# A change to a kernel

A Trainium2 kernel in raw Bass. Each change is traced through the code before it is run; then its result is given, and at the end why.

## The inputs

From the reference program:

~~~python
kernel_name = 'mk_audio_tower_d1_tok_aud1d512_r4_7c423b'
~~~

The reference program's inputs, by name, type and shape:

~~~text
x: float32 [64, 20000]
L0_attn_W_slow: float32 [2576, 128]
L0_attn_W_out: float32 [128, 512]
L0_attn_ln_gamma: float32 [128]
L0_attn_ln_beta: float32 [128]
L0_ffn_gate_w: float32 [8, 128]
L0_ffn_gate_b: float32 [8]
L0_ffn_sw1: float32 [2, 512, 128]
L0_ffn_sb1: float32 [2, 512]
L0_ffn_sw2: float32 [2, 128, 512]
L0_ffn_sb2: float32 [2, 128]
L0_ffn_rw1: float32 [8, 512, 128]
L0_ffn_rb1: float32 [8, 512]
L0_ffn_rw2: float32 [8, 128, 512]
L0_ffn_rb2: float32 [8, 128]
~~~

## The kernel

This version passes the check below. Parts that the changes do not touch are left out, as marked.

~~~python
from contextlib import ExitStack
import concourse.bass as bass
import numpy as np
from concourse import mybir
F32 = mybir.dt.float32
ALU = mybir.AluOpType
ACT = mybir.ActivationFunctionType
AX_X = mybir.AxisListType.X
P = 128
S, NF = 64, 158
LEN = 20000
HOP = 128
IN = 128
H, D = 8, 64
HD = H * D
NE, NSH, F = 8, 2, 512
EXPERTS = NE + NSH
FC = F // P
TILES = 80
REAL_TILES = NF // 2
FRAMES = 2 * TILES
UNITS = 4
GROUP = 16
PAIRS = FRAMES // GROUP // 2
PT = GROUP
POOL_SHARE = 12
HEAD_STEPS = 8
TURN0, ROUND, KEYS, LAST, TEMP, NORMED, READOUT, RING_USES = 0, 4, 28, 31, 35, 37, 38, 39
OWN_USES = RING_USES - 4
M_USE = (0, 1, 3, 5)
T_USE = (2, 4, 6, 7)
KEY, SCORE, VALUE, STATE = range(4)
PARTS = [(kind, t, g) for t in range(S) for kind in (KEY, SCORE, VALUE, STATE) for g in range(2)]
def part_weight(kind, t):
    return (1.0, 1.0, 1.0, 6.0)[kind] + (t + 1) * ((0.35, 1.0, 0.35, 1.0)[kind] if t >= 8 else 1.0) * 0.6
PART_START = np.cumsum([0.0] + [part_weight(kind, t) for kind, t, _ in PARTS])
TILE_0_END = PART_START[8 * HEAD_STEPS]
def position(k, f):
    if k == 0:
        return TILE_0_END * max(0.0, (f - LOAD_PART) / (1 - LOAD_PART))
    return TILE_0_END + (PART_START[-1] - TILE_0_END) * (k - 1 + f) / (PT - 1)
def parts_between(k, f, until):
    if k is None:
        return []
    a, b = position(k, f), position(k, until)
    return [p for p, start in zip(PARTS, PART_START) if a - 1e-6 <= start < b - 1e-6]
# ... lines 47 to 62 stand in the diff
PROJ = 5 * HD + 2 * H
def tiles_and_recurrence(nc, frames_d, mdct_d, wslow_d, gamma_d, beta_d, masks_d, res_d, rk_d, u_d, z_d, h_d):
    with ExitStack() as ctx:
        def sb(name, shape):
            return ctx.enter_context(nc.sbuf_tensor(name, shape, F32))
        def ps(name, shape):
            return ctx.enter_context(nc.psum_tensor(name, shape, F32))
        def sem(name):
            return ctx.enter_context(nc.semaphore(name))
        wslow = sb("wslow", [P, PROJ])
        mdct = sb("mdct", [P, 2, IN])
        gamma = sb("gamma", [P, 1])
        beta = sb("beta", [P, 1])
        masks = sb("masks", [P, 3, P])
        ident, mask_strict, mask_causal = masks[:, 0, :], masks[:, 1, :], masks[:, 2, :]
        minus_half = sb("minus_half", [P, 1])
        frames = sb("frames", [P, 3 * S])
        stats = sb("stats", [P, 2, 6])
        meanvar = sb("meanvar", [P, 2, 2])
        vareps = sb("vareps", [P, 2])
        rstd = sb("rstd", [P, 2])
        x1 = sb("x1", [P, IN])
        res = sb("res", [P, IN])
        normed = sb("normed", [P, IN])
        normedT = sb("normedT", [P, P])
        bexp = sb("bexp", [P, 2 * H])
        bexp1 = sb("bexp1", [P, 2 * H])
        rate = sb("rate", [P, 2 * H])
        rowmax = sb("rowmax", [P, 3, H])
        rowsum = sb("rowsum", [P, 3, H])
        rowinv = sb("rowinv", [P, 3, H])
        expd = sb("expd", [P, 3, HD])
        soft = sb("soft", [P, 3, HD])
        values = sb("values", [P, 2, HD])
        kqT = sb("kqT", [P, H // 2, 2, P])
        rkT = sb("rkT", [P, H // 2, P])
        PW = [sb(f"PW{u}", [P, 4, P]) for u in range(UNITS)]
        Q = [sb(f"Q{u}", [P, 4, P]) for u in range(UNITS)]
        X = [sb(f"X{n}", [P, H, D]) for n in range(2)]
        T16 = [sb(f"T16{n}", [P, H, D]) for n in range(2)]
        AT = sb("AT", [P, H, P])
        zrow = sb("zrow", [P, HD])
        K = [sb(f"K{g}", [P, S, D]) for g in range(2)]
        U = [sb(f"U{g}", [P, S, D]) for g in range(2)]
        Z = [sb(f"Z{g}", [P, S, D]) for g in range(2)]
        prod = [sb(f"prod{g}", [P, S, D]) for g in range(2)]
        expo = [sb(f"expo{g}", [P, D]) for g in range(2)]
        shifted = [sb(f"shifted{g}", [P, D]) for g in range(2)]
        scores = [sb(f"scores{g}", [P, S]) for g in range(2)]
        read = [sb(f"read{g}", [P, D]) for g in range(2)]
        hmax = [sb(f"hmax{g}", [P, 1]) for g in range(2)]
        esum = [sb(f"esum{g}", [P, 1]) for g in range(2)]
        einv = [sb(f"einv{g}", [P, 1]) for g in range(2)]
        ab = [ps(f"ab{n}", [P, 512]) for n in range(3)]
        ring = [ps(f"ring{n}", [P, 512]) for n in range(3)]
# ... lines 118 to 139 left out
        shifted_ok = sem("shifted_ok")
# ... lines 141 to 177 left out
        def exists(i, use):
            if not isinstance(i, int):
# ... lines 180 to 182 left out
        def ring_taker(i, use):
            use -= 3
            while True:
                if use < 0:
                    i, use = i - 1, use + RING_USES
                if isinstance(i, int) and i < -2:
# ... lines 189 to 216 left out
        def _(sp):
            def load_frames(j):
                if not (isinstance(j, int) and j == 0):
# ... lines 220 to 247 left out
            def load_pair(x):
                for s in (rk_out, u_out, z_out):
                    sp.wait_ge(s, 32 * PT * (x + 1))
                    sp.sem_inc(held, 1)
                if not (isinstance(x, int) and x == 0):
                    for g in range(2):
                        sp.wait_ge(read_ok[g], S * x)
                        sp.sem_inc(held, 1)
                    sp.wait_ge(h_out, 32 * PT * x)
                    sp.sem_inc(held, 1)
                for c, (t, n) in enumerate(((0, HEAD_STEPS), (HEAD_STEPS, S - HEAD_STEPS))):
                    for g in range(2):
                        for sbuf, dram in ((K, rk_d), (U, u_d), (Z, z_d)):
                            sp.dma_start(sbuf[g][:, t:t + n, :].rearrange("p t d -> p (t d)"),
                                         chains(dram, x, g, t, n)).then_inc(loaded[c], 16)
            def store_h(x, k):
                done, before = STEPS_DONE[k], STEPS_DONE[k - 1] if k else 0
                for g in range(2):
                    sp.wait_ge(h_ok[g], S * x + done)
                    sp.sem_inc(held, 1)
                    if done < S:
                        sp.wait_ge(hshift_ok[g], (S - 1) * x + done)
                        sp.sem_inc(held, 1)
                    sp.dma_start(chains(h_d, x, g, before, done - before),
                                 Z[g][:, before:done, :].rearrange("p t d -> p (t d)")).then_inc(h_out, 16)
            def body(i, rest, ln, x, k):
                if ln is not None:
                    load_frames(ln)
                if rest is not None:
                    store_rk(rest)
                if ln is not None:
                    store_res(ln)
                sp.wait_ge(x_ok, 12 * i + 12)
                sp.sem_inc(held, 1)
                for w in range(2):
                    sp.dma_start(per_chain(u_d, i, w), X[1][w * S:(w + 1) * S, :, :]).then_inc(u_out, 16)
                sp.wait_ge(ring_read, OWN_USES * (i + 1))
                sp.sem_inc(held, 1)
                for w in range(2):
                    sp.dma_start(per_chain(z_d, i, w), zrow[w * S:(w + 1) * S, :]
                                 .rearrange("p (h d) -> p h d", h=H)).then_inc(z_out, 16)
                if k is not None:
                    store_h(x, k)
            schedule(sp, prologue, body, load_pair, store_h)
            sp.wait_ge(res_out, 16 * TILES)
            sp.wait_ge(rk_out, 32 * TILES)
            sp.wait_ge(u_out, 32 * TILES)
            sp.wait_ge(z_out, 32 * TILES)
            sp.wait_ge(h_out, 32 * PT * PAIRS)
        @block.tensor
        def _(pe):
            def project(j, name, slot):
                c = COL[name]
                n = 2 * H if name == "b" else HD
                pe.matmul(ab[slot][:, 0:n], normedT[:], wslow[:, c:c + n], start=True, stop=True)\
                    .then_inc(proj_full, 1)
# ... lines 304 to 313 stand in the diff
            def turn_normed(j):
                pe.wait_ge(normed_ok, j + 1)
                bank = take_ring(j - 2, NORMED)
                pe.transpose(bank[:, 0:P], normed[:], ident).then_inc(normed_full, 1)
            def project_bkq(j):
                pe.wait_ge(normedT_ok, j + 1)
                if isinstance(j, int) and j == 0:
                    pe.wait_ge(res_ok, 1)
                else:
                    pe.wait_ge(masked_ok, 6 * (j - 1) + 4)
                project(j, "b", 1)
                project(j, "k", 2)
                project(j, "q", 0)
            def project_rk_v(j):
                pe.wait_ge(bexp_ok, j + 1)
                project(j, "rk", 1)
                pe.wait_ge(shifted_ok, 3 * j + 1)
                project(j, "v", 2)
            def project_rv(j):
                pe.wait_ge(shifted_ok, 3 * j + 2)
                project(j, "rv", 0)
            def turn_keys(j):
                for n in range(3):
                    pe.wait_ge(soft_ok, 3 * j + n + 1)
                    bank = take_ring(j - 1, KEYS + n)
                    for c in range(H // 2):
                        last = pe.transpose(bank[:, c * P:(c + 1) * P], soft[:, n, c * P:(c + 1) * P], ident)
                    last.then_inc(keys_full, 1)
            def take_ring(i, use):
                before = ring_taker(i, use)
                if before:
                    pe.wait_ge(*before)
                return ring[use % 3]
            def gram(slot, lhs, rhs, odd):
                rows = slice(odd * D, odd * D + D)
                for c in range(H // 2):
                    last = pe.matmul(ab[slot][:, c * P:(c + 1) * P], lhs[rows, c, :], rhs[rows, c, :],
                                     start=True, stop=True)
                last.then_inc(gram_full, 1)
            def causal_grams(j, odd):
                if odd == 0:
                    if isinstance(j, int) and j == TILES - 1:
                        pe.wait_ge(masked_ok, 6 * j + 2)
                    else:
                        pe.wait_ge(values_ok, 2 * (j + 1) + 1)
                else:
                    if isinstance(j, int) and j == TILES - 1:
                        pe.wait_ge(masked_ok, 6 * j + 3)
                    else:
                        pe.wait_ge(values_ok, 2 * (j + 1) + 2)
                gram((2, 0)[odd], kqT[:, :, 0, :], kqT[:, :, 1, :], odd)
            def strict_grams(j, system):
                first = isinstance(j, int) and j == 0
                pe.wait_ge(turned_ok, 3 * j + (1, 3)[system])
                if system == 0:
                    if first:
                        pe.wait_ge(res_ok, 2)
                        pe.wait_ge(values_ok, 1)
                    else:
                        if not (isinstance(j, int) and j == TILES - 1):
# ... lines 374 to 386 left out
            def start_x(j):
                pe.wait_ge(values_ok, 2 * j + 2)
                if not (isinstance(j, int) and j == 0):
# ... lines 390 to 397 left out
            def product(i, level, u):
                use = ROUND + 8 * level + M_USE[u] if level < 3 else LAST + u
                q_use = TURN0 + u if level == 0 else ROUND + 8 * (level - 1) + T_USE[u]
                pe.wait_ge(ring_read, OWN_USES * i + own(q_use) + 1)
                if level:
                    pe.wait_ge(x_ok, 12 * i + 2 * (level - 1) + u // 2 + 1)
                bank = take_ring(i, use)
                for n in range(4):
                    h = 4 * (u % 2) + n
                    o = bank[:, n * P:(n + 1) * P]
                    rhs = X[u // 2][:, h, :] if level else values[:, u // 2, h * D:(h + 1) * D]
                    mm = add_power(u, n, rhs, False)
                    if level < 3:
# ... lines 411 to 417 left out
            def turn_power(i, level, u):
                if level == -1:
                    pe.wait_ge(masked_ok, 6 * i + 2 * (u // 2) + 2)
                    use = TURN0 + u
                else:
                    pe.wait_ge(ring_read, OWN_USES * i + own(ROUND + 8 * level + M_USE[u]) + 1)
                    use = ROUND + 8 * level + T_USE[u]
# ... lines 425 to 455 left out
            def round_(i, level):
                product(i, level, 0)
                product(i, level, 1)
                turn_power(i, level, 0)
                product(i, level, 2)
                turn_power(i, level, 1)
                product(i, level, 3)
                turn_power(i, level, 2)
                turn_power(i, level, 3)
# ... lines 465 to 477 left out
            def body(i, rest, ln, x, k):
                for u in range(UNITS):
                    turn_power(i, -1, u)
                if rest is not None:
                    project_bkq(rest)
                round_(i, 0)
                if rest is not None:
                    project_rk_v(rest)
                round_(i, 1)
                if rest is not None:
                    project_rv(rest)
                if ln is not None:
                    frame_products(ln)
                causal_grams(i, 0)
                round_(i, 2)
                causal_grams(i, 1)
                if rest is not None:
                    turn_keys(rest)
                for u in range(UNITS):
# ... lines 497 to 499 left out
                if rest is not None:
                    strict_grams(rest, 0)
                for n in range(2):
                    finish_x(i, 5, n)
                if rest is not None:
                    strict_grams(rest, 1)
                if ln is not None:
                    turn_normed(ln)
# ... lines 508 to 510 left out
                if rest is not None:
                    start_x(rest)
            schedule(pe, prologue, body, lambda x: None, lambda x, k: None)
        @block.vector
        def _(dve):
# ... lines 516 to 522 left out
            def norm1_stats(j):
                dve.wait_ge(mdct_full, j + 1)
                norm_stats(j, 0, ab[1][:, 0:IN])
            def norm1(j):
                dve.wait_ge(rstd_ok, 2 * j + 1)
                dve.tensor_scalar(x1[:], ab[1][:, 0:IN], meanvar[:, 0, 0:1], rstd[:, 0:1], ALU.subtract, ALU.mult)\
                    .then_inc(x1_ok, 1)
                dve.wait_ge(x1_ok, j + 1)
                if not (isinstance(j, int) and j == 0):
                    dve.wait_ge(res_out, 16 * j)
                dve.tensor_tensor(res[:], ab[1][:, 0:IN], x1[:], ALU.add).then_inc(res_ok, 1)
                norm_stats(j, 1, x1[:])
            def norm2(j):
                dve.wait_ge(rstd_ok, 2 * j + 2)
                dve.tensor_scalar(normed[:], x1[:], meanvar[:, 1, 0:1], rstd[:, 1:2], ALU.subtract, ALU.mult)\
                    .then_inc(normed_ok, 1)
            def rates(j):
                dve.wait_ge(bexp_ok, j + 1)
                dve.tensor_scalar(bexp1[:], bexp[:], 1.0, None, ALU.add).then_inc(bexp1_ok, 1)
                dve.wait_ge(bexp1_ok, j + 1)
                dve.reciprocal(rate[:], bexp1[:]).then_inc(rate_ok, 1)
            def shift(j, n):
                src = ab[(2, 0, 1)[n]][:, 0:HD].rearrange("p (h d) -> p h d", h=H)
                dve.wait_ge(proj_full, 6 * j + (2, 3, 4)[n])
                dve.tensor_reduce(rowmax[:, n, :], src, AX_X, ALU.max).then_inc(rowmax_ok, 1)
                dve.wait_ge(rowmax_ok, 3 * j + n + 1)
                if not (isinstance(j, int) and j == 0):
                    dve.wait_ge(soft_ok, 3 * (j - 1) + n + 1)
                dve.tensor_tensor(expd[:, n, :].rearrange("p (h d) -> p h d", h=H), src,
                                  rowmax[:, n, :].unsqueeze(2).to_broadcast([P, H, D]), ALU.subtract)\
                    .then_inc(shifted_ok, 1)
            def scale_values(j, n):
                dve.wait_ge(proj_full, 6 * j + 5 + n)
                if n == 0:
                    dve.wait_ge(rate_ok, j + 1)
                    if not (isinstance(j, int) and j == 0):
                        dve.wait_ge(x_full, 12 * j - 10)
                dve.tensor_tensor(values[:, n, :].rearrange("p (h d) -> p h d", h=H),
                                  ab[(2, 0)[n]][:, 0:HD].rearrange("p (h d) -> p h d", h=H),
                                  rate[:, n * H:(n + 1) * H].unsqueeze(2).to_broadcast([P, H, D]), ALU.mult)\
                    .then_inc(values_ok, 1)
            def sums(j, n):
                dve.wait_ge(exp_ok, 3 * j + n + 1)
                dve.tensor_reduce(rowsum[:, n, :], expd[:, n, :].rearrange("p (h d) -> p h d", h=H), AX_X, ALU.add)\
                    .then_inc(rowsum_ok, 1)
                dve.wait_ge(rowsum_ok, 3 * j + n + 1)
                dve.reciprocal(rowinv[:, n, :], rowsum[:, n, :]).then_inc(rowinv_ok, 1)
            def mask_strict_grams(j, use):
                system, odd = use // 2, use % 2
                bank = ab[(1, 2, 0, 1)[use]]
                dve.wait_ge(gram_full, 6 * j + use + 1)
                for c in range(H // 2):
                    h = 2 * c + odd
                    last = dve.scalar_tensor_tensor(out=PW[2 * system + h // 4][:, h % 4, :],
                                                    in0=bank[:, c * P:(c + 1) * P],
                                                    scalar=rate[:, system * H + h:system * H + h + 1],
                                                    in1=mask_strict, op0=ALU.mult, op1=ALU.mult)
                last.then_inc(masked_ok, 1)
            def mask_causal_grams(j, odd):
                dve.wait_ge(gram_full, 6 * j + 4 + odd + 1)
                if not (isinstance(j, int) and j == 0):
                    dve.wait_ge(ring_full, OWN_USES * j)
                dve.tensor_tensor(AT[:].rearrange("p (n b) c -> p b n c", b=2)[:, odd, :, :],
                                  ab[(2, 0)[odd]][:].rearrange("p (n c) -> p n c", c=P),
                                  mask_causal.unsqueeze(1).to_broadcast([P, H // 2, P]), ALU.mult)\
                    .then_inc(masked_ok, 1)
# ... lines 589 to 595 left out
                    dve.wait_ge(start_ok[g], x + 1)
                else:
                    dve.wait_ge(hexp_ok[g], (S - 1) * x + t)
                    dve.reciprocal(einv[g][:], esum[g][:]).then_inc(einv_ok[g], 1)
                dve.tensor_tensor(prod[g][:, m:n, :], K[g][:, m:n, :],
                                  expo[g][:].unsqueeze(1).to_broadcast([P, n - m, D]), ALU.mult)\
                    .then_inc(kprod_ok[g], 1)
            def key_scores(x, t, g):
                n, m = t + 1, pool_rows(t)
                dve.wait_ge(kprod_ok[g], S * x + t + 1)
                if m:
                    dve.wait_ge(kprod_pool[g], POOL_STEPS * x + t - POOL_FIRST + 1)
                dve.tensor_reduce(scores[g][:, 0:n], prod[g][:, 0:n, :], AX_X, ALU.add).then_inc(score_ok[g], 1)
            def value_products(x, t, g):
                n, m = t + 1, pool_rows(t)
                dve.wait_ge(score_ok[g], S * x + t + 1)
                dve.tensor_tensor(prod[g][:, m:n, :], U[g][:, m:n, :], scores[g][:, m:n].unsqueeze(2)
                                  .to_broadcast([P, n - m, D]), ALU.mult).then_inc(uprod_ok[g], 1)
            def state(x, t, g):
                n, m = t + 1, pool_rows(t)
                dve.wait_ge(uprod_ok[g], S * x + t + 1)
                if m:
                    dve.wait_ge(uprod_pool[g], POOL_STEPS * x + t - POOL_FIRST + 1)
                dve.tensor_reduce(read[g][:], prod[g][:, 0:n, :].rearrange("p s d -> p d s"), AX_X, ALU.add)\
                    .then_inc(read_ok[g], 1)
                dve.wait_ge(read_ok[g], S * x + t + 1)
                if t:
                    dve.wait_ge(einv_ok[g], (S - 1) * x + t)
                dve.scalar_tensor_tensor(out=Z[g][:, t, :], in0=read[g][:], scalar=einv[g][:], in1=Z[g][:, t, :],
                                         op0=ALU.mult, op1=ALU.add).then_inc(h_ok[g], 1)
                if t < S - 1:
                    dve.wait_ge(h_ok[g], S * x + t + 1)
                    dve.tensor_reduce(hmax[g][:], Z[g][:, t, :], AX_X, ALU.max).then_inc(hmax_ok[g], 1)
                    dve.wait_ge(hmax_ok[g], (S - 1) * x + t + 1)
                    dve.tensor_scalar(shifted[g][:], Z[g][:, t, :], hmax[g][:], None, ALU.subtract)\
                        .then_inc(hshift_ok[g], 1)
            def recur(x, k, f, until):
                for kind, t, g in parts_between(k, f, until):
                    (key_products, key_scores, value_products, state)[kind](x, t, g)
            def prologue():
                dve.memset(minus_half[:], -0.5).then_inc(half_set, 1)
                dve.wait_ge(consts_in, 16 * 5)
                norm1_stats(0)
                norm1(0)
                norm2(0)
                rates(0)
                for n in range(3):
                    shift(0, n)
                for n in range(2):
                    scale_values(0, n)
                for n in range(3):
                    sums(0, n)
                norm1_stats(1)
                norm1(1)
                norm2(1)
# ... lines 651 to 672 stand in the diff
        @block.scalar
        def _(act):
            def scale_normedT(j):
                act.wait_ge(normed_full, j + 1)
                if not (isinstance(j, int) and j == 0):
                    act.wait_ge(proj_full, 6 * j)
                act.activation(normedT[:], ring[NORMED % 3][:, 0:P], ACT.Identity, bias=beta[:], scale=gamma[:])\
                    .then_inc(normedT_ok, 1)
            def exp_rates(j):
                act.wait_ge(proj_full, 6 * j + 1)
                act.activation(bexp[:], ab[1][:, 0:2 * H], ACT.Exp, scale=-1.0).then_inc(bexp_ok, 1)
            def exp_rows(j, n):
                act.wait_ge(shifted_ok, 3 * j + n + 1)
                act.activation(expd[:, n, :], expd[:, n, :], ACT.Exp).then_inc(exp_ok, 1)
            def copy_turned(j):
                if not (isinstance(j, int) and j == 0):
                    act.wait_ge(gram_full, 6 * j)
                for n in range(3):
                    act.wait_ge(keys_full, 3 * j + n + 1)
                    dst = kqT[:, :, n, :] if n < 2 else rkT[:]
                    act.copy(dst, ring[(KEYS + n) % 3][:].rearrange("p (c t) -> p c t", c=H // 2))\
                        .then_inc(turned_ok, 1)
            def copy_power(i, level, u):
                use = ROUND + 8 * level + M_USE[u] if level < 3 else LAST + u
                act.wait_ge(ring_full, OWN_USES * i + own(use) + 1)
                dst = PW[u] if level < 3 else Q[u]
                act.copy(dst[:].rearrange("p n c -> p (n c)"), ring[use % 3][:]).then_inc(ring_read, 1)
            def copy_q(i, level, u):
                use = TURN0 + u if level == -1 else ROUND + 8 * level + T_USE[u]
                act.wait_ge(ring_full, OWN_USES * i + own(use) + 1)
                act.copy(Q[u][:].rearrange("p n c -> p (n c)"), ring[use % 3][:]).then_inc(ring_read, 1)
            def copy_x(i, stage, s):
                act.wait_ge(x_full, 12 * i + 2 * stage + s + 1)
                if s == 1 and stage == 0 and not (isinstance(i, int) and i == 0):
                    act.wait_ge(u_out, 32 * i)
                act.copy(X[s][:], xps[s][:]).then_inc(x_ok, 1)
            def copy_temp(i, s):
                act.wait_ge(ring_full, OWN_USES * i + own(TEMP + s) + 1)
                act.copy(T16[s][:].rearrange("p h d -> p (h d)"), ring[(TEMP + s) % 3][:]).then_inc(ring_read, 1)
            def copy_z(i):
                if not (isinstance(i, int) and i == 0):
                    act.wait_ge(z_out, 32 * i)
                act.wait_ge(ring_full, OWN_USES * (i + 1))
                act.copy(zrow[:], ring[READOUT % 3][:]).then_inc(ring_read, 1)
            def exp_state(x, t, g):
                act.wait_ge(hshift_ok[g], (S - 1) * x + t + 1)
                act.activation(expo[g][:], shifted[g][:], ACT.Exp, accum_out=esum[g][:]).then_inc(hexp_ok[g], 1)
            def recur(x, k, f, until):
                for kind, t, g in parts_between(k, f, until):
                    if kind == STATE and t < S - 1:
                        exp_state(x, t, g)
            def prologue():
                act.wait_ge(consts_in, 16 * 5)
                scale_normedT(0)
                exp_rates(0)
                for n in range(3):
# ... lines 729 to 757 stand in the diff
        @block.gpsimd
        def _(pool):
            def rstd_of(j, n):
                pool.wait_ge(vareps_ok, 2 * j + n + 1)
                pool.tensor_tensor(rstd[:, n:n + 1], vareps[:, n:n + 1], minus_half[:], ALU.pow).then_inc(rstd_ok, 1)
            def normalise(j, n):
                if n == 0 and not (isinstance(j, int) and j == 0):
                    pool.wait_ge(turned_ok, 3 * j)
                    pool.wait_ge(rk_out, 32 * j)
                pool.wait_ge(rowinv_ok, 3 * j + n + 1)
                pool.tensor_tensor(soft[:, n, :].rearrange("p (h d) -> p h d", h=H),
                                   expd[:, n, :].rearrange("p (h d) -> p h d", h=H),
                                   rowinv[:, n, :].unsqueeze(2).to_broadcast([P, H, D]), ALU.mult)\
                    .then_inc(soft_ok, 1)
            def key_products(x, t, g):
                m = pool_rows(t)
                if t == POOL_FIRST:
                    pool.wait_ge(loaded[1], 96 * (x + 1))
                pool.wait_ge(hexp_ok[g], (S - 1) * x + t)
                pool.tensor_tensor(prod[g][:, 0:m, :], K[g][:, 0:m, :],
                                   expo[g][:].unsqueeze(1).to_broadcast([P, m, D]), ALU.mult)\
                    .then_inc(kprod_pool[g], 1)
            def value_products(x, t, g):
                m = pool_rows(t)
                pool.wait_ge(score_ok[g], S * x + t + 1)
                pool.tensor_tensor(prod[g][:, 0:m, :], U[g][:, 0:m, :], scores[g][:, 0:m].unsqueeze(2)
                                   .to_broadcast([P, m, D]), ALU.mult).then_inc(uprod_pool[g], 1)
            def recur(x, k, f, until):
                for kind, t, g in parts_between(k, f, until):
                    if kind in (KEY, VALUE) and pool_rows(t):
                        (key_products if kind == KEY else value_products)(x, t, g)
            def prologue():
                pool.wait_ge(half_set, 1)
                rstd_of(0, 0)
                rstd_of(0, 1)
                for n in range(3):
                    normalise(0, n)
# ... lines 795 to 812 stand in the diff
def feed_forward(nc, h_d, res_d, wout_d, gatew_d, gateb_d, w1_d, b1_d, w2_d, b2_d, ident_d, out):
    with ExitStack() as ctx:
        def sb(name, shape):
            return ctx.enter_context(nc.sbuf_tensor(name, shape, F32))
        def ps(name, shape):
            return ctx.enter_context(nc.psum_tensor(name, shape, F32))
        def sem(name):
            return ctx.enter_context(nc.semaphore(name))
        T = BATCH * P
        N = TILES // BATCH
        ident = sb("ident3", [P, P])
        wout = sb("wout", [P, HD // P, IN])
        gatew = sb("gatew", [P, NE])
        gateb = sb("gateb", [P, NE])
        w1 = sb("w1", [P, EXPERTS, F])
        b1 = sb("b1", [P, EXPERTS * FC])
        w2 = sb("w2", [P, EXPERTS, FC, IN])
        b2 = sb("b2", [EXPERTS, IN])
        minus_half = sb("minus_half3", [P, BATCH])
        hs = sb("hs", [P, BATCH, HD])
        hsT = sb("hsT", [P, 2, HD // P, P])
        res = sb("res3", [P, BATCH, IN])
        acc = sb("acc", [P, BATCH, IN])
        stats = sb("stats3", [P, BATCH, 6])
        meanvar = sb("meanvar3", [P, BATCH, 2])
        vareps = sb("vareps3", [P, BATCH])
        rstd = sb("rstd3", [P, BATCH])
        x2 = sb("x2", [P, BATCH, IN])
        x2T = sb("x2T", [P, T])
        logit = sb("logit", [P, BATCH, NE])
        lmax = sb("lmax", [P, BATCH])
        lsum = sb("lsum", [P, BATCH])
        linv = sb("linv", [P, BATCH])
        lexp = sb("lexp", [P, BATCH, NE])
        prob = sb("prob", [P, BATCH, NE])
        top = sb("top", [P, BATCH, 8])
        above = sb("above", [P, BATCH, NE])
        equal = sb("equal", [P, BATCH, NE])
        rank = [sb(f"rank{n}", [P, BATCH, NE]) for n in range(3)]
        nabove = sb("nabove", [P, BATCH])
        room = sb("room", [P, BATCH, NE])
        chosen = sb("chosen", [P, BATCH, NE])
        cw = sb("cw", [P, BATCH, EXPERTS])
        cwT = sb("cwT", [EXPERTS, BATCH, P])
        hid = [sb(f"hid{n}", [P, FC, T]) for n in range(2)]
        tp = [ps(f"tp{n}", [P, 512]) for n in range(2)]
        op = ps("op", [P, 512])
        up = [ps(f"up{n}", [P, 512]) for n in range(3)]
        dn = [ps(f"dn{n}", [P, 512]) for n in range(2)]
        held = sem("held3")
        weights_in = sem("weights_in")
        consts_ok = sem("consts_ok")
        hs_in = sem("hs_in")
        res_in = sem("res_in")
        hsp_full = sem("hsp_full")
        hsT_ok = sem("hsT_ok")
# ... lines 869 to 900 left out
        def _(sp):
            def load(i):
                if not (isinstance(i, int) and i == 0):
# ... lines 904 to 915 left out
            def store(i):
                last = isinstance(i, int) and i == N - 1
# ... lines 918 to 923 left out
            for n, (t, d) in enumerate(weights):
# ... lines 925 to 935 left out
        def _(pe):
            def body(i):
                first = isinstance(i, int) and i == 0
# ... lines 939 to 977 left out
            def project(i, k):
# ... lines 979 to 981 left out
                elif not (isinstance(i, int) and i == 0):
# ... lines 983 to 987 left out
            def expert_up(i, e):
                for f in range(FC):
# ... lines 990 to 993 left out
                    elif not (isinstance(i, int) and i == 0):
# ... lines 995 to 997 left out
            def expert_down(i, e):
# ... lines 999 to 1001 left out
                elif not (isinstance(i, int) and i == 0):
# ... lines 1003 to 1041 left out
        def _(dve):
            def body(i):
                first = isinstance(i, int) and i == 0
# ... lines 1045 to 1076 left out
            def route(i):
# ... lines 1078 to 1103 left out
                for n, step in enumerate((1, 2, 4)):
                    dve.tensor_copy(rank[n][:, :, 0:step], src[:, :, 0:step])
                    dve.tensor_tensor(rank[n][:, :, step:NE], src[:, :, step:NE], src[:, :, 0:NE - step],
# ... lines 1107 to 1153 left out
def kernel(x, L0_attn_W_slow, L0_attn_W_out, L0_attn_ln_gamma, L0_attn_ln_beta, L0_ffn_gate_w, L0_ffn_gate_b,
# ... lines 1155 to 1180 left out
    named, args = {}, []
    for name, a in arrays.items():
        a = np.ascontiguousarray(a)
        named[f"in_{name}"] = a
        args.append(nc.dram_tensor(f"in_{name}", a.shape, mybir.dt.from_np(a.dtype), kind="ExternalInput").ap())
    args.append(nc.dram_tensor("out_0", (S, NF, IN), F32, kind="ExternalOutput").ap())
    audio_tower(nc, *args)
    r = run_bass_kernel_spmd(nc, [named], core_ids=[0])
    return r.results[0]["out_0"]
~~~

## The check

Each version is built for the chip and then run in the instruction-level simulator with its race detector on. The run must end, and the outputs must be finite and agree with the reference within bounds. A version can fail by a data race, a semaphore race, a deadlock, NaN or inf, wrong values, a read of memory that it has not written, or a refusal by the build. The simulator fills memory that was never written with NaN and refuses most reads of bytes that still belong to an earlier tile. The race detector takes semaphore waits and drains, with what follows from them, as order. Queue order serves between TensorE's matmuls and transposes, except in the row-tile case below; on another engine it does not order a compute instruction's write after an earlier compute instruction's read, whatever the distance. It also counts as data races, when nothing orders them, two engines on one PSUM bank and 32-partition quadrant, reads included; two matmuls from different row tiles of one tiling mode into one bank and quadrant; and two Pool instructions in which different Q7 cores both read or both write the same 16 partitions, the cores being counted from each operand's start partition. A wait on an engine's compute instruction covers its earlier compute instructions. Most reads of SBUF or PSUM bytes last written under another tensor's name are refused, padding included.

## Change 1, to the kernel above

~~~diff
--- before.py
+++ after.py
@@ -47,16 +47,6 @@
 LOAD_PART = 0.25
 STEPS_DONE = [sum(1 for p, start in zip(PARTS, PART_START) if p[0] == STATE and p[2] == 1
                   and start < position(k, 1.0) - 1e-6) for k in range(PT)]
-AT_RATES = 0.12
-AT_SHIFT = (0.14, 0.18, 0.32)
-AT_VALUES = (0.36, 0.52)
-AT_SUMS = (0.40, 0.42, 0.46)
-AT_CAUSAL = (0.60, 0.68)
-AT_NORM = (0.54, 0.58, 0.62)
-AT_STRICT = (0.86, 0.88, 0.92, 0.95)
-AT_SOFT = (0.42, 0.46, 0.50)
-AT_RSTD = (0.56, 0.60)
-AT_ACT = (0.14, 0.28, 0.32, 0.46, 0.62, 0.80, 0.90)
 BATCH = 4
 EPS = 1e-5
 COL = {"k": 0, "q": HD, "rk": 2 * HD, "v": 3 * HD, "rv": 4 * HD, "b": 5 * HD}
@@ -304,10 +294,7 @@
             def frame_products(j):
                 pe.wait_ge(frames_in, 16 * (j + 1))
                 if not (isinstance(j, int) and j == 0):
-                    if isinstance(j, int) and j == 1:
-                        pe.wait_ge(shifted_ok, 3)
-                    else:
-                        pe.wait_ge(shifted_ok, 3 * (j - 1) + 3)
+                    pe.wait_ge(shifted_ok, 3 * j)
                 pe.matmul(ab[1][:, 0:IN], frames[:, 0:P], mdct[:, 0, :], start=True, stop=False)
                 pe.matmul(ab[1][:, 0:IN], frames[:, S:S + P], mdct[:, 1, :], start=False, stop=True)\
                     .then_inc(mdct_full, 1)
@@ -651,22 +638,53 @@
                 for use in range(4):
                     mask_strict_grams(0, use)
             def body(i, rest, ln, x, k):
-                steps = []
-                if rest is not None:
-                    steps += [(AT_RATES, rates, rest)]
-                    steps += [(AT_SHIFT[n], shift, rest, n) for n in range(3)]
-                    steps += [(AT_VALUES[n], scale_values, rest, n) for n in range(2)]
-                    steps += [(AT_SUMS[n], sums, rest, n) for n in range(3)]
-                    steps += [(AT_STRICT[n], mask_strict_grams, rest, n) for n in range(4)]
-                steps += [(AT_CAUSAL[n], mask_causal_grams, i, n) for n in range(2)]
+                recur(x, k, 0.00, 0.08)
+                if rest is not None:
+                    rates(rest)
+                    shift(rest, 0)
+                recur(x, k, 0.08, 0.13)
+                if rest is not None:
+                    shift(rest, 1)
+                recur(x, k, 0.13, 0.21)
+                if rest is not None:
+                    sums(rest, 0)
+                recur(x, k, 0.21, 0.28)
+                if rest is not None:
+                    shift(rest, 2)
+                    scale_values(rest, 0)
+                recur(x, k, 0.28, 0.34)
+                if rest is not None:
+                    sums(rest, 1)
+                recur(x, k, 0.34, 0.43)
+                if rest is not None:
+                    sums(rest, 2)
+                    scale_values(rest, 1)
+                recur(x, k, 0.43, 0.47)
                 if ln is not None:
-                    steps += [(AT_NORM[0], norm1_stats, ln), (AT_NORM[1], norm1, ln), (AT_NORM[2], norm2, ln)]
-                at = 0.0
-                for f, step, *args in sorted(steps, key=lambda a: a[0]):
-                    recur(x, k, at, f)
-                    step(*args)
-                    at = f
-                recur(x, k, at, 1.0)
+                    norm1_stats(ln)
+                recur(x, k, 0.47, 0.52)
+                mask_causal_grams(i, 0)
+                recur(x, k, 0.52, 0.58)
+                if ln is not None:
+                    norm1(ln)
+                recur(x, k, 0.58, 0.63)
+                mask_causal_grams(i, 1)
+                recur(x, k, 0.63, 0.70)
+                if ln is not None:
+                    norm2(ln)
+                recur(x, k, 0.70, 0.83)
+                if rest is not None:
+                    mask_strict_grams(rest, 0)
+                recur(x, k, 0.83, 0.86)
+                if rest is not None:
+                    mask_strict_grams(rest, 1)
+                recur(x, k, 0.86, 0.92)
+                if rest is not None:
+                    mask_strict_grams(rest, 2)
+                recur(x, k, 0.92, 0.95)
+                if rest is not None:
+                    mask_strict_grams(rest, 3)
+                recur(x, k, 0.95, 1.00)
             def alone(x, k):
                 recur(x, k, 0.0, 1.0)
             schedule(dve, prologue, body, lambda x: None, alone)
@@ -729,29 +747,77 @@
                     exp_rows(0, n)
                 copy_turned(0)
                 scale_normedT(1)
-            def round_(level):
-                return [(copy_power, level, 0), (copy_power, level, 1), (copy_x, level, 0), (copy_q, level, 0),
-                        (copy_power, level, 2), (copy_q, level, 1), (copy_power, level, 3), (copy_x, level, 1),
-                        (copy_q, level, 2), (copy_q, level, 3)]
+            def round_(i, level, x, k, f, until):
+                def meanwhile(n):
+                    recur(x, k, f + (until - f) * n / 10, f + (until - f) * (n + 1) / 10)
+                copy_power(i, level, 0)
+                meanwhile(0)
+                copy_power(i, level, 1)
+                meanwhile(1)
+                copy_x(i, level, 0)
+                meanwhile(2)
+                copy_q(i, level, 0)
+                meanwhile(3)
+                copy_power(i, level, 2)
+                meanwhile(4)
+                copy_q(i, level, 1)
+                meanwhile(5)
+                copy_power(i, level, 3)
+                meanwhile(6)
+                copy_x(i, level, 1)
+                meanwhile(7)
+                copy_q(i, level, 2)
+                meanwhile(8)
+                copy_q(i, level, 3)
+                meanwhile(9)
             def body(i, rest, ln, x, k):
-                at = 0.0
-                for until, steps in (
-                        (AT_ACT[0], [(copy_q, -1, u) for u in range(UNITS)] + [(exp_rates,), (exp_rows, 0)]),
-                        (AT_ACT[1], round_(0)),
-                        (AT_ACT[2], [(exp_rows, 1), (exp_rows, 2)]),
-                        (AT_ACT[3], round_(1)),
-                        (AT_ACT[4], round_(2)),
-                        (AT_ACT[5], [(copy_turned,), (copy_power, 3, 0), (copy_power, 3, 1), (copy_x, 3, 0),
-                                     (copy_power, 3, 2), (copy_power, 3, 3), (copy_x, 3, 1)]),
-                        (AT_ACT[6], [(copy_x, 4, 0), (copy_x, 4, 1), (copy_temp, 0), (copy_temp, 1)]),
-                        (1.0, [(scale_normedT,), (copy_x, 5, 0), (copy_x, 5, 1), (copy_z,)])):
-                    for n, (step, *args) in enumerate(steps):
-                        tile = rest if step in (exp_rates, exp_rows, copy_turned) else ln if step == scale_normedT else i
-                        if tile is not None:
-                            step(tile, *args)
-                        f = at + (until - at) * (n + 1) / len(steps)
-                        recur(x, k, at + (until - at) * n / len(steps), f)
-                    at = until
+                copy_q(i, -1, 0)
+                copy_q(i, -1, 1)
+                recur(x, k, 0.00, 0.04)
+                copy_q(i, -1, 2)
+                copy_q(i, -1, 3)
+                recur(x, k, 0.04, 0.06)
+                if rest is not None:
+                    exp_rates(rest)
+                recur(x, k, 0.06, 0.10)
+                if rest is not None:
+                    exp_rows(rest, 0)
+                round_(i, 0, x, k, 0.10, 0.24)
+                if rest is not None:
+                    exp_rows(rest, 1)
+                round_(i, 1, x, k, 0.24, 0.42)
+                if rest is not None:
+                    exp_rows(rest, 2)
+                round_(i, 2, x, k, 0.42, 0.61)
+                if rest is not None:
+                    copy_turned(rest)
+                recur(x, k, 0.61, 0.64)
+                copy_power(i, 3, 0)
+                recur(x, k, 0.64, 0.67)
+                copy_power(i, 3, 1)
+                copy_x(i, 3, 0)
+                recur(x, k, 0.67, 0.70)
+                copy_power(i, 3, 2)
+                recur(x, k, 0.70, 0.73)
+                copy_power(i, 3, 3)
+                copy_x(i, 3, 1)
+                recur(x, k, 0.73, 0.76)
+                copy_x(i, 4, 0)
+                recur(x, k, 0.76, 0.79)
+                copy_x(i, 4, 1)
+                recur(x, k, 0.79, 0.84)
+                copy_temp(i, 0)
+                recur(x, k, 0.84, 0.87)
+                copy_temp(i, 1)
+                recur(x, k, 0.87, 0.91)
+                if ln is not None:
+                    scale_normedT(ln)
+                recur(x, k, 0.91, 0.94)
+                copy_x(i, 5, 0)
+                recur(x, k, 0.94, 0.97)
+                copy_x(i, 5, 1)
+                copy_z(i)
+                recur(x, k, 0.97, 1.00)
             def alone(x, k):
                 recur(x, k, 0.0, 1.0)
             schedule(act, prologue, body, lambda x: None, alone)
@@ -795,18 +861,22 @@
                 rstd_of(1, 0)
                 rstd_of(1, 1)
             def body(i, rest, ln, x, k):
-                at = 0.0
-                for n in range(3):
-                    if rest is not None:
-                        recur(x, k, at, AT_SOFT[n])
-                        normalise(rest, n)
-                        at = AT_SOFT[n]
-                for n in range(2):
-                    if ln is not None:
-                        recur(x, k, at, AT_RSTD[n])
-                        rstd_of(ln, n)
-                        at = AT_RSTD[n]
-                recur(x, k, at, 1.0)
+                recur(x, k, 0.00, 0.24)
+                if rest is not None:
+                    normalise(rest, 0)
+                recur(x, k, 0.24, 0.37)
+                if rest is not None:
+                    normalise(rest, 1)
+                recur(x, k, 0.37, 0.45)
+                if rest is not None:
+                    normalise(rest, 2)
+                recur(x, k, 0.45, 0.48)
+                if ln is not None:
+                    rstd_of(ln, 0)
+                recur(x, k, 0.48, 0.59)
+                if ln is not None:
+                    rstd_of(ln, 1)
+                recur(x, k, 0.59, 1.00)
             def alone(x, k):
                 recur(x, k, 0.0, 1.0)
             schedule(pool, prologue, body, lambda x: None, alone)
~~~

### Trace

1. Hunks in order.
 - Hunk 1 deletes the `AT_*` tables (fractions only).
 - Hunk 2, `frame_products`: the wait on `shifted_ok` before PE writes `ab[1]` becomes `3 * j`.
 - Hunk 3, VectorE `body`: the sorted step list becomes a written order. It touches `expd`, `rowsum`, `rowinv`, `values`, `x1`, `normed`, `AT`, `PW`, banks `ab[0..2]`, and their semaphores.
 - Hunk 4, ScalarE `round_` and `body`: written out with new fractions; ring copies, `X`, `bexp`, `expd`, `kqT`, `normedT`.
 - Hunk 5, Pool `body`: `normalise` and `rstd_of` at new fractions.
 - No buffer, shape, operand or instruction is new.

2. Hunk 1. Does a name survive its definition? The bodies that read `AT_RATES`, `AT_ACT` and the rest are all replaced. The `AT` in `mask_causal_grams` is an SBUF tensor made by `sb("AT", ...)`. PE and SP pass no-op recurrence lambdas or `store_h`, so the printed code needs no table.

3. Hunk 2. Old: j=1 waits 3, otherwise `3 * (j - 1) + 3`. At j=2 that is 6, and `3 * j` is 6; at j=79 both are 237. The values are identical, so bank `ab[1]` is still taken only after `shift(rest, 2)`, with rest=j-1.

4. Are recurrence parts lost or repeated? VectorE intervals run 0, .08, .13, .21, .28, .34, .43, .47, .52, .58, .63, .70, .83, .86, .92, .95, 1 without a gap. ScalarE: 0, .04, .06, .10, three rounds to .24, .42, .61, then .64, .67, .70, .73, .76, .79, .84, .87, .91, .94, .97, 1. Pool: 0, .24, .37, .45, .48, .59, 1. Inside a round, `f + (until - f) * n / 10` is the end of one piece and the start of the next, by the same expression. The final end may differ from .24 by rounding, far below the `1e-6` margin that both bounds share. Each part runs once per engine.

5. VectorE order. Old: rates, shift 0, 1, 2, values 0, sums 0, 1, 2, values 1, norm1_stats, norm1, causal 0, norm2, causal 1, strict 0-3. New: rates, shift 0, 1, sums 0, shift 2, values 0, sums 1, sums 2, values 1, norm1_stats, causal 0, norm1, causal 1, norm2, strict 0-3. Do counts keep their meaning? `shifted_ok` still rises in order n=0,1,2, as do `rowsum_ok`, `rowinv_ok` and `values_ok`. `masked_ok` still goes causal 0, 1 of i (6i+5, 6i+6), then strict of i+1 (6i+7 to 6i+10).

6. Can `sums(rest, 0)` before `shift(rest, 2)` block? For j=1, sums 0 waits `exp_ok` 4, from `exp_rows(1, 0)`, which needs `shifted_ok` 4, from shift 0. ScalarE gets there at fraction .10, VectorE waits at .21. ScalarE recurrence before .10 needs only VectorE states before .10. That closes.

7. `exp_rows(rest, 2)` now follows ScalarE's `round_(i, 1)`. Does `sums(rest, 2)` then wait on something that waits on VectorE?
 - ScalarE reaches it at .42 and VectorE waits at .43, so every `hshift_ok` that ScalarE wants has been issued.
 - PE's round 1 follows `project_rk_v`, which needs `bexp_ok` and `shifted_ok` 3j+1, both early. `project_rv` and `causal_grams(i, 0)` come after round 1.
 - `scale_values(rest, 1)` waits for `rv`. PE's last turn in round 1 needs `copy_power(1, 3)`, which ScalarE issues after recurrence to .24+.18*.6=.348, below .43.
 - In the other direction, `exp_rows` 0, 1, 2 at .10, .24, .42 need shifts at VectorE .08, .13, .28. No cycle.

8. Remaining cross waits, producer fraction against consumer fraction.
 - rates: `exp_rates` .06, VectorE .08. shift 2 at .28 needs PE past round 0, whose last turn needs ScalarE .184.
 - Pool normalise 0, 1, 2 at .24, .37, .45 need sums at .21, .34, .43.
 - rstd 0: Pool .48 after norm1_stats .47; norm1 at .58 follows it. rstd 1: Pool .59 after norm1's statistics at .58; norm2 at .70 follows it.
 - causal 1 at .63 needs PE round 2, whose last turn needs ScalarE .42+.19*.6=.534.
 - `copy_turned` at .61 needs `turn_keys`, hence Pool .45, and `causal_grams(i, 1)`, hence values 1 at .43.
 - strict 0 at .83: ScalarE's stage 3 and 4 copies finish by .79. strict 2 at .92: `finish_x(i, 5)` comes first on PE and needs the stage 4 copies, issued by .79.
 - `scale_normedT` at .91 needs `turn_normed`, after norm2 at .70 and the second strict grams, which reuse `ab[1]` after strict 0 at .83.
 Each consumer lies after its producer, so the margins hold.

9. k=0 needs its own look: `position` is 0 up to f=.25, so fractions below that run no parts. VectorE first recurs in .21-.28 and may then wait for a load; SP issues `load_pair` on work of earlier tiles, and nothing before .28 in this body feeds it. The first bodies have k None and run only tile steps.

10. Data hazards of moved VectorE steps. The Trainium skill (VectorE) says the DRAIN after every op does not make a same-engine read-after-write safe; in this kernel waits carry the order.
 - `rowsum` and `rowinv`: sums(j,n) waits on `exp_ok`, which follows shift(j,n); that shift waited `soft_ok` 3(j-1)+n+1, so Pool's old read is done. The reciprocal keeps its `rowsum_ok` wait.
 - `expd[:, 2]`: shift 2 keeps its `soft_ok` wait and ScalarE keeps `shifted_ok`; sums 0 touches only slice 0.
 - `values`: values 0 keeps `x_full` 12j-10 = 12i+2, both level-0 products, before values 1.
 - `x1`, `stats`, `meanvar`: `mdct_full` comes from PE after `shifted_ok` 3j, which is later than the previous body's norm steps.
 - `AT`: causal 0 keeps `ring_full` `OWN_USES * j`.

11. PSUM banks. The skill's PSUM page makes two engines on one bank and quadrant an error, reads included. Causal 0 reads `ab[2]` before norm1 finishes with `ab[1]`. Could PE start strict grams in `ab[1]` under norm1, now that causal 0's `masked_ok` no longer implies norm1? The tile-0 branch waits `res_ok` 2 as well as `values_ok` 1, naming norm1(1) directly. The later branch opens with `if not (isinstance(j, int) and j == TILES - 1):`, exactly the case where an `ln` exists; its waits are left out. Independently, `use 2` on `ab[0]` needs causal 1, which is now after norm1, but use 0 on `ab[1]` comes earlier. This one point rests on the unseen line; the printed shape fits a `res_ok` wait.

12. ScalarE hazards: `copy_turned` keeps `gram_full` 6j, `scale_normedT` keeps `proj_full` 6j, `copy_z` keeps `z_out`. Ring copies stay in the former order, so `ring_read` counts hold. Moving `exp_rows(rest, 2)` past round 1 changes no ring count: it signals `exp_ok`, still n=0,1,2. At i=79 rest and ln are None, and causal 0 and 1 still run.

13. Weighing: the order on each queue keeps every count, the fractions form no cycle, and moved steps carry their own waits. The riskiest access is strict grams into `ab[1]` against norm1's read, closed for tile 0 by `pe.wait_ge(res_ok, 2)` and only by likelihood for later tiles. The forecast is a pass.

Verdict before the run: it passes the check (chance of passing: 90 in 100).

### Result

The version passed the check.

## Why change 1 passed

A near version deadlocked:

~~~text
DeadlockException: Deadlock detected!
simulate(): machine quiescent with 13 timeline(s) still parked — deadlock:
  Core 0: ACT waits for DVE, DVE waits for ACT.
  The program has branches, so an instruction said to be still to come may never run.
  Core 0: ACT is stuck at I-29324 (Activation, kernel.py:739): hshift_ok0 (Sem158) is 2 and must be >= 3. DVE I-18512 (TensorScalarPtr, kernel.py:617) adds 1 on each pass of its loop, and DVE is stuck in that loop at I-18595; 188 more instructions would add to it.
  Core 0: DVE is stuck at I-18595 (TensorReduce, kernel.py:553): exp_ok (Sem122) is 53 and must be >= 54. ACT I-29217 (Activation, 
~~~

From that version to this one:

~~~diff
--- before.py
+++ after.py
@@ -656,11 +656,9 @@
                 if rest is not None:
                     sums(rest, 1)
-                recur(x, k, 0.34, 0.39)
+                recur(x, k, 0.34, 0.43)
                 if rest is not None:
                     sums(rest, 2)
-                recur(x, k, 0.39, 0.44)
-                if rest is not None:
                     scale_values(rest, 1)
-                recur(x, k, 0.44, 0.47)
+                recur(x, k, 0.43, 0.47)
                 if ln is not None:
                     norm1_stats(ln)
@@ -870,8 +868,8 @@
                 if rest is not None:
                     normalise(rest, 1)
-                recur(x, k, 0.37, 0.42)
+                recur(x, k, 0.37, 0.45)
                 if rest is not None:
                     normalise(rest, 2)
-                recur(x, k, 0.42, 0.48)
+                recur(x, k, 0.45, 0.48)
                 if ln is not None:
                     rstd_of(ln, 0)
~~~

It holds because VectorE's wait on `exp_ok` now stands later in the recurrence than the ScalarE step that feeds it. ScalarE issues `exp_rows(rest, 2)` after its recurrence to 0.42; VectorE issues `sums(rest, 2)` after `recur(x, k, 0.34, 0.43)`. So every `hshift_ok` that ScalarE needs on the way to 0.42 has already been issued.

The near version placed `sums(rest, 2)` after `recur(x, k, 0.34, 0.39)`. Its message fits: `exp_ok` at 53 needing 54 is `3 * j + n + 1` with j=17, n=2. ACT waits for `hshift_ok0` 3, which is `exp_state` at x=0, t=2. With k=0, that state part starts at 67.2 in `PART_START`; `position(0, f)` is 59.1 at 0.39, 71.8 at 0.42 and 76.0 at 0.43. ACT needed the part before `exp_rows`, and DVE would issue it only after `sums`. Each queue runs in order, so neither moves.

Pool's `normalise(rest, 2)` moved from 0.42 to 0.45, staying behind `sums(rest, 2)`; leaving it at 0.42 is not run. The deciding rule comes from the code and the message: a waiting step must not precede recurrence parts that its producer's queue needs first.

On a chip. No chip run of this version is shown, and a pass in the simulator leaves that open.

The trace in hindsight. The forecast was right. Step 7 decided it, by setting ScalarE's 0.42 against VectorE's 0.43 for `sums(rest, 2)`; step 8 did the same for the other pairs, Pool's 0.45 against 0.43 included. Step 11 rested on left-out lines: the waits of `strict_grams` for tiles after 0. The pass reports no conflict on `ab[1]` there, but does not show which line orders it. Step 8's strict-gram pairs and step 9's load order also lean on left-out waits and the unprinted `schedule`; the pass settles both for the simulator.

To carry over. When engines interleave tile steps with a shared recurrence at written fractions, compare each wait's fraction with that of the step that feeds it: a consumer placed earlier can deadlock if a recurrence part that the producer's queue needs falls between the two.
